# A change to a kernel

A Trainium2 kernel in Tile for eight cores. Each change is traced through the code before it is run; then its result is given, and at the end why.

## The inputs

From the reference program:

~~~python
kernel_name = 'mk_decoder_postln_d1_seqx_r8_bc095a'
~~~

The reference program's inputs, by name, type and shape, before any split over the cores:

~~~text
x: bfloat16 [8, 128, 256]
ctx_512: bfloat16 [8, 128, 64]
L0_attn_in_proj_w: bfloat16 [1024, 256]
L0_attn_conv_w: bfloat16 [512, 4]
L0_attn_x_proj_w: bfloat16 [160, 512]
L0_attn_dt_proj_w: bfloat16 [512, 128]
L0_attn_dt_proj_b: bfloat16 [512]
L0_attn_A_log: bfloat16 [512, 16]
L0_attn_D: bfloat16 [512]
L0_attn_out_proj_w: bfloat16 [256, 512]
L0_xattn_Wq: bfloat16 [2048, 256]
L0_xattn_w_kc_q: bfloat16 [16, 128, 192]
L0_xattn_w_kc_kv: bfloat16 [16, 128, 64]
L0_xattn_W_qr: bfloat16 [16, 192, 64]
L0_xattn_W_kr: bfloat16 [16, 64, 64]
L0_xattn_Wo: bfloat16 [256, 2048]
L0_ffn_w_up: bfloat16 [512, 256]
L0_ffn_w_down: bfloat16 [256, 512]
~~~

## The kernel

This version passes the check below.

~~~python
import ml_dtypes
import numpy as np
import concourse.bass as bass
from concourse import mybir
F32 = mybir.dt.float32
BF = mybir.dt.bfloat16
AF = mybir.ActivationFunctionType
OP = mybir.AluOpType
AX = mybir.AxisListType
bf16 = ml_dtypes.bfloat16
ALL8 = ("core_a", "core_b", "hbm")
EPS = 1e-5
MAGIC = 12582912.0
def input_shard_spec():
    return {
        "x": (None, ALL8, None),
        "L0_xattn_Wq": (ALL8, None),
        "L0_xattn_w_kc_q": (ALL8, None, None),
        "L0_xattn_w_kc_kv": (ALL8, None, None),
        "L0_xattn_W_qr": (ALL8, None, None),
        "L0_xattn_W_kr": (ALL8, None, None),
        "L0_xattn_Wo": (None, ALL8),
    }
def _rope(length, dim):
    inv = 1.0 / 10000.0 ** (np.arange(0, dim, 2, dtype=np.float32) / dim)
    f = np.arange(length, dtype=np.float32)[:, None] * inv[None, :]
    return np.repeat(np.sin(f), 2, axis=-1), np.repeat(np.cos(f), 2, axis=-1)
def _consts():
    ident = np.eye(128, dtype=np.float32)
    h = np.array([[1.0]])
    while h.shape[0] < 512:
        h = np.block([[h, h], [h, -h]])
    had = h.reshape(4, 128, 512).transpose(1, 0, 2)
    selc = np.zeros((16, 16, 128), np.float32)
    for n in range(16):
        selc[n, n] = 1.0
    selm = np.zeros((128, 8, 128), np.float32)
    for g in range(2):
        for l in range(8):
            selm[64 * g + l, l] = 1.0
    s, c = _rope(128, 192)
    lo = np.concatenate([np.arange(96), np.arange(32)])
    mid = np.arange(32, 96)
    own = [lo, lo + 96, np.concatenate([mid, mid + 96])]
    swp = [lo + 96, lo, np.concatenate([mid + 96, mid])]
    sgn = [np.ones(128), -np.ones(128), np.concatenate([np.ones(64), -np.ones(64)])]
    tabq = np.zeros((8, 128, 2, 3, 8, 16), np.float32)
    for r in range(8):
        sb, cb = s[16 * r:16 * r + 16], c[16 * r:16 * r + 16]
        for k in range(3):
            tabq[r, :, 0, k] = cb[:, own[k]].T[:, None, :]
            tabq[r, :, 1, k] = (sgn[k][None, :] * sb[:, swp[k]]).T[:, None, :]
    s, c = _rope(128, 64)
    sk = s.copy()
    sk[:, :32] = -s[:, :32]
    tabk = np.stack([c, sk], axis=1)
    return (ident.astype(bf16), had.astype(bf16), selc.astype(bf16), selm.astype(bf16),
            tabq.reshape(8 * 128, 768).astype(bf16), tabk.astype(bf16))
def kernel(tc, ins, outs):
    nc = tc.nc
    V, S, G, T = nc.vector, nc.scalar, nc.gpsimd, nc.tensor
    out = outs[0]
    x, ctx = ins["x"], ins["ctx_512"]
    c_ident, c_had, c_selc, c_selm, c_tabq, c_tabk = _consts()
    d_ident = nc.inline_tensor(c_ident, name="c_ident")
    d_had = nc.inline_tensor(c_had, name="c_had")
    d_selc = nc.inline_tensor(c_selc, name="c_selc")
    d_selm = nc.inline_tensor(c_selm, name="c_selm")
    d_tabq = nc.inline_tensor(c_tabq, name="c_tabq")
    d_tabk = nc.inline_tensor(c_tabk, name="c_tabk")
    with tc.sbuf_pool(name="w", bufs=1) as W, tc.sbuf_pool(name="s3", bufs=3) as S3, \
            tc.psum_pool(name="pm", bufs=6) as PM, tc.psum_pool(name="py", bufs=1) as PY, \
            tc.psum_pool(name="pb", bufs=1) as PB:
        def sb(name, shape, dt=BF, tag=None):
            return W.tile(shape, dt, name=name, tag=tag or name)
        def bank(dt=F32):
            return PM.tile([128, 512 if dt == F32 else 1024], dt, name="bank", tag="bank")
        def bgbank(dt=F32):
            return PB.tile([128, 512 if dt == F32 else 1024], dt, name="bgbank", tag="bgbank")
        wz = sb("wz", [128, 512])
        V.memset(wz[:], 0.0)
        xt = sb("xt", [128, 256])
        nc.sync.dma_start(xt[:], x[:, :, :].rearrange("l b d -> (l b) d"))
        ident = sb("ident", [128, 128])
        nc.scalar.dma_start(ident[:], d_ident[:, :])
        win = sb("win", [128, 8, 256])
        win_src = ins["L0_attn_in_proj_w"][:, :].rearrange("(c p) d -> p c d", p=128)
        nc.sync.dma_start(win[:, 0:4, :], win_src[:, 0:4, :])
        convw = sb("convw", [128, 4, 4])
        nc.scalar.dma_start(convw[:], ins["L0_attn_conv_w"][:, :].rearrange("(c p) k -> p c k", p=128))
        alog = sb("alog", [128, 4, 16])
        nc.scalar.dma_start(alog[:], ins["L0_attn_A_log"][:, :].rearrange("(c p) n -> p c n", p=128))
        nc.sync.dma_start(win[:, 4:8, :], win_src[:, 4:8, :])
        wx = sb("wx", [128, 512])
        nc.sync.dma_start(wx[:], ins["L0_attn_x_proj_w"][0:128, :])
        wdt = sb("wdt", [128, 4, 128])
        nc.sync.dma_start(wdt[:], ins["L0_attn_dt_proj_w"][:, :].rearrange("(c p) r -> p c r", p=128))
        biasw = sb("biasw", [128, 512])
        V.memset(biasw[:], 0.0)
        wxb = sb("wxb", [32, 512])
        nc.sync.dma_start(wxb[:], ins["L0_attn_x_proj_w"][128:160, :])
        nc.sync.dma_start(biasw[0:1, :], ins["L0_attn_dt_proj_b"][:].unsqueeze(0))
        wqr = sb("wqr", [96, 2, 2, 64])
        for hf in range(2):
            nc.sync.dma_start(wqr[:, hf], ins["L0_xattn_W_qr"][:, 96 * hf:96 * hf + 96, :].rearrange("g q r -> q g r"))
        wkr = sb("wkr", [64, 2, 64])
        nc.sync.dma_start(wkr[:], ins["L0_xattn_W_kr"][:, :, :].rearrange("g d r -> d g r"))
        wo = sb("wo", [128, 2, 256])
        nc.sync.dma_start(wo[:], ins["L0_xattn_Wo"][:, :].rearrange("(t p) k -> p t k", p=128))
        wq = sb("wq", [128, 2, 256])
        nc.sync.dma_start(wq[:], ins["L0_xattn_Wq"][:, :].rearrange("(g k) d -> k g d", g=2))
        wkq = sb("wkq", [128, 2, 192])
        nc.sync.dma_start(wkq[:], ins["L0_xattn_w_kc_q"][:, :, :].rearrange("g k q -> k g q"))
        wkv = sb("wkv", [128, 2, 64])
        nc.sync.dma_start(wkv[:], ins["L0_xattn_w_kc_kv"][:, :, :].rearrange("g k q -> k g q"))
        dvec = sb("dvec", [128, 4])
        nc.sync.dma_start(dvec[:], ins["L0_attn_D"][:].rearrange("(c p) -> p c", p=128))
        selc = sb("selc", [16, 16, 128])
        nc.sync.dma_start(selc[:], d_selc[:, :, :])
        wout = sb("wout", [128, 2, 512])
        nc.sync.dma_start(wout[:], ins["L0_attn_out_proj_w"][:, :].rearrange("(t p) d -> p t d", p=128))
        ctxt = sb("ctxt", [128, 8, 64])
        nc.sync.dma_start(ctxt[:], ctx[:, :, :].rearrange("l k d -> k l d"))
        tabk = sb("tabk", [128, 2, 64])
        nc.sync.dma_start(tabk[:], d_tabk[:, :, :])
        wup = sb("wup", [128, 4, 256])
        nc.sync.dma_start(wup[:], ins["L0_ffn_w_up"][:, :].rearrange("(t p) d -> p t d", p=128))
        wdn = sb("wdn", [128, 2, 512])
        nc.sync.dma_start(wdn[:], ins["L0_ffn_w_down"][:, :].rearrange("(t p) d -> p t d", p=128))
        tabq = sb("tabq", [128, 2, 384])
        pid = nc.sync.partition_id()
        nc.sync.dma_start(tabq[:].rearrange("p a c -> p (a c)"), d_tabq[bass.ds(pid * 128, 128), :])
        selm = sb("selm", [128, 8, 128])
        nc.sync.dma_start(selm[:], d_selm[:, :, :])
        had = sb("had", [128, 4, 512])
        nc.sync.dma_start(had[:], d_had[:, :, :])
        def warm(n, w=512, front=False):
            ps = PY.tile([128, 512], F32, name="psY", tag="psY") if front else bgbank()
            for _ in range(n):
                T.matmul(ps[:, 0:w], wz[:, 0:128], wz[:, 0:w], start=True, stop=True)
        def tpose(src, nblk, n=128, ps=None, o=0):
            ps = ps or bank(BF)
            for t in range(nblk):
                T.transpose(ps[:, o + t * n:o + t * n + n], src[:, t * 128:t * 128 + 128], ident[:])
            return ps
        def flat(t):
            return t.rearrange("p a b -> p (a b)")
        ET = mybir.EngineType
        order = tc.manual_schedule(engines={ET.PE, ET.DVE, ET.Activation, ET.Pool})
        order.__enter__()
        dum = sb("dum", [128, 1], F32)
        xpad = sb("xpad", [128, 4, 176])
        V.memset(xpad[:, :, 0:48], 0.0)
        xpal = sb("xpal", [128, 4, 176])
        V.memset(xpal[:, :, 0:48], 0.0)
        ones = sb("ones", [128, 128])
        V.memset(ones[:], 1.0)
        mhalf = sb("mhalf", [128, 1], F32)
        G.memset(mhalf[:], -0.5)
        onesf = sb("onesf", [128, 128], F32)
        G.memset(onesf[:], 1.0)
        magic = sb("magic", [128, 1], F32)
        G.memset(magic[:], MAGIC)
        qr0 = sb("qr0", [128, 2, 128])
        qr1 = sb("qr1", [128, 3, 64])
        krb = sb("krb", [128, 128])
        nm = [sb("nm%d" % lh, [128, 128]) for lh in range(2)]
        for t in (qr0, qr1, krb, nm[0], nm[1]):
            G.memset(t[:], 0.0)
        kv1 = sb("kv1", [128, 8, 80])
        G.memset(kv1[:, :, 64:80], 1.0)
        warm(7, front=True)
        aexp = sb("aexp", [128, 64], F32)
        xT = sb("xT", [128, 2, 128])
        winT = sb("winT", [128, 2, 2, 512])
        def win_transposed(half, t, e):
            ps = bank(BF)
            for c in range(4):
                T.transpose(ps[:, c * 128:c * 128 + 128], win[:, half * 4 + c, t * 128:t * 128 + 128], ident[:])
            if e is V:
                V.tensor_copy(winT[:, half, t], ps[:, 0:512])
            else:
                S.copy(winT[:, half, t], ps[:, 0:512])
        def in_proj(half):
            ps = bank()
            for c in range(4):
                for t in range(2):
                    T.matmul(ps[:, c * 128:c * 128 + 128], winT[:, half, t, c * 128:c * 128 + 128], xT[:, t, :],
                             start=(t == 0), stop=(t == 1))
            return ps
        cdiag = sb("cdiag", [128, 4, 4, 128])
        def conv_diag(e, c):
            e.tensor_tensor(cdiag[:, c], ident[:].unsqueeze(1).to_broadcast([128, 4, 128]),
                            convw[:, c, :].unsqueeze(2).to_broadcast([128, 4, 128]), OP.mult)
        adiag = sb("adiag", [128, 4, 16, 128])
        def a_diag(e, idx):
            for i in idx:
                e.tensor_scalar(adiag[:, i // 16, i % 16, :], ident[:], aexp[:, i:i + 1], -1.0, OP.mult, OP.mult)
        ps = tpose(xt, 2)
        V.tensor_copy(flat(xT[:]), ps[:, 0:256])
        for t in range(2):
            win_transposed(0, t, V if t == 0 else S)
        warm(2, front=True)
        S.activation(aexp[:], flat(alog[:]), AF.Exp)
        conv_diag(G, 3)
        conv_diag(V, 0)
        conv_diag(V, 1)
        a_diag(G, range(1, 56, 2))
        psx = in_proj(0)
        pxin = psx[:].rearrange("p (c t) -> p c t", c=4)
        S.copy(xpad[:, :, 48:176], pxin)
        conv_diag(V, 2)
        V.tensor_tensor(xpal[:, :, 48:176], pxin, xpad[:, :, 48:176], OP.subtract)
        psxc = bank()
        def conv(i, src):
            for c in range(4):
                for k in range(4):
                    T.matmul(psxc[:, c * 128:c * 128 + 128], cdiag[:, c, k, :], src[:, c, k * 16:k * 16 + 128],
                             start=(k == 0 and i == 0 and c == 0), stop=(k == 3 and i == 1), skip_group_check=True)
        win_transposed(1, 0, S)
        S.activation(dum[:], mhalf[:], AF.Silu)
        conv(0, xpad)
        win_transposed(1, 1, V)
        conv(1, xpal)
        wxT = sb("wxT", [128, 4, 160])
        a_diag(V, range(0, 12, 2))
        ps = bank(BF)
        for c in range(4):
            T.transpose(ps[:, c * 160:c * 160 + 128], wx[:, c * 128:c * 128 + 128], ident[:])
            T.transpose(ps[:, c * 160 + 128:c * 160 + 160], wxb[:, c * 128:c * 128 + 128], ident[0:32, 0:32])
        V.tensor_copy(flat(wxT[:]), ps[:, 0:640])
        psz = in_proj(1)
        wdtT = sb("wdtT", [128, 512])
        ps = tpose(flat(wdt[:]), 4)
        u = sb("u", [128, 4, 128])
        uf = sb("uf", [128, 4, 128], F32)
        ul = sb("ul", [128, 4, 128])
        S.activation(flat(u[:]), psxc[:], AF.Silu)
        S.activation(flat(uf[:]), psxc[:], AF.Silu)
        V.tensor_tensor(ul[:], uf[:], u[:], OP.subtract)
        V.tensor_copy(wdtT[:], ps[:, 0:512])
        send = sb("send", [128, 1536])
        every = sb("every", [128, 8, 1536])
        foldT = sb("foldT", [128, 768])
        wk = wkq[:].rearrange("p g (h q) -> p g h q", h=2)
        def fold_q(t):
            ps = bgbank()
            lq = wq[:, :, t * 128:t * 128 + 128]
            T.matmul(ps[:, 0:256].rearrange("p (h q) -> p h q", h=2)[:, :, 0:96], lq[:, 0], wk[:, 0],
                     start=True, stop=True, skip_group_check=True)
            T.matmul(ps[:, 0:256].rearrange("p (h q) -> p h q", h=2)[:, :, 96:128], lq[:, 1], wk[:, 1, :, 0:32],
                     start=False, stop=True, skip_group_check=True)
            T.matmul(ps[:, 256:384].rearrange("p (h q) -> p h q", h=2), lq[:, 1], wk[:, 1, :, 32:96],
                     start=False, stop=True, skip_group_check=True)
            return ps
        zs = sb("zs", [128, 4, 128])
        S.activation(flat(zs[:]), psz[:], AF.Silu)
        S.activation(dum[:], mhalf[:], AF.Softplus)
        psr = bank()
        psdt = bank()
        psbc = bank()
        for c in range(4):
            T.matmul(psr[:, 0:128], wxT[:, c, 0:128], u[:, c, :], start=(c == 0), stop=False)
        for c in range(4):
            T.matmul(psdt[:, c * 128:c * 128 + 128], biasw[:, c * 128:c * 128 + 128], ones[:], start=(c == 0), stop=False,
                     skip_group_check=True)
        for c in range(4):
            T.matmul(psbc[:, 0:16], u[:, c, :], wxT[:, c, 128:144], start=(c == 0), stop=(c == 3))
        for c in range(4):
            T.matmul(psr[:, 0:128], wxT[:, c, 0:128], ul[:, c, :], start=False, stop=(c == 3))
        for j in (1, 0):
            for i, src in enumerate((u, ul)):
                for c in range(4):
                    T.matmul(psbc[0:16, 128 + 128 * j:256 + 128 * j], wxT[:, c, 128 + 16 * j:144 + 16 * j], src[:, c, :],
                             start=(c == 0 and i == 0), stop=(c == 3 and i == 1))
        dtr = sb("dtr", [128, 128])
        V.tensor_copy(dtr[:], psr[:, 0:128])
        dtl = sb("dtl", [128, 128])
        V.tensor_tensor(dtl[:], psr[:, 0:128], dtr[:], OP.subtract)
        delta = sb("delta", [128, 4, 128])
        for i, src in enumerate((dtr, dtl)):
            for c in range(4):
                T.matmul(psdt[:, c * 128:c * 128 + 128], wdtT[:, c * 128:c * 128 + 128], src[:], start=False, stop=(i == 1),
                         skip_group_check=True)
        a_diag(V, range(12, 16, 2))
        cT = sb("cT", [16, 128])
        V.tensor_copy(cT[:], psbc[0:16, 256:384])
        btok = sb("btok", [128, 16])
        V.tensor_copy(btok[:], psbc[:, 0:16])
        bdiag = sb("bdiag", [128, 8, 16, 16])
        def b_diag(e, l):
            e.tensor_tensor(bdiag[:, l], btok[:].unsqueeze(2).to_broadcast([128, 16, 16]),
                            ident[:, l * 16:l * 16 + 16].unsqueeze(1).to_broadcast([128, 16, 16]), OP.mult)
        b_diag(V, 0)
        S.activation(flat(delta[:]), psdt[:], AF.Softplus)
        S.activation(dum[:], mhalf[:], AF.Exp)
        a_diag(V, range(16, 22, 2))
        du = sb("du", [128, 4, 128])
        V.tensor_tensor(du[:], delta[:], u[:], OP.mult)
        bcr = sb("bcr", [16, 256], F32)
        bcT = sb("bcT", [16, 128], F32)
        psft = PY.tile([128, 1024], BF, name="psYb", tag="psY")
        for hf in range(2):
            T.transpose(psft[:, hf * 96:hf * 96 + 96], wqr[:, hf].rearrange("q g r -> q (g r)"), ident[0:96, 0:96])
        T.transpose(psft[:, 192:256], wkr[:].rearrange("d g r -> d (g r)"), ident[0:64, 0:64])
        for g in range(2):
            for t in range(2):
                T.transpose(psft[:, 256 + g * 256 + t * 128:256 + g * 256 + t * 128 + 128],
                            wo[:, t, g * 128:g * 128 + 128], ident[:])
        cb = sb("cb", [128, 8, 16, 16])
        def c_bcast(q, e, ps):
            for j in range(4):
                T.matmul(ps[:, j * 128:j * 128 + 128], selc[:, q * 4 + j, :], cT[:], start=True, stop=True)
            dst = cb[:, :, q * 4:q * 4 + 4, :].rearrange("p l n b -> p n l b")
            src = ps[:].rearrange("p (n l b) -> p n l b", n=4, l=8)
            if e is S:
                S.copy(dst, src)
            else:
                V.tensor_copy(dst, src)
        LH = ((1, 4), (4, 8))
        dA = [[sb("dA%d%d" % (p, i), [128, b - a, 2, 16, 16]) for i, (a, b) in enumerate(LH)] for p in range(2)]
        def decay(i, k, ps=None):
            l0, l1 = LH[i]
            nt = 16 * (l1 - l0)
            p, c, q = k // 4, (k // 2) % 2, k % 2
            ps = ps or bank()
            for j in range(8):
                T.matmul(ps[:, j * nt:j * nt + nt], adiag[:, 2 * p + c, 8 * q + j, :],
                         delta[:, 2 * p + c, 16 * l0:16 * l1], start=True, stop=True)
            S.activation(dA[p][i][:, :, c, 8 * q:8 * q + 8, :].rearrange("p l n b -> p n l b"),
                         ps[:, 0:8 * nt].rearrange("p (n l b) -> p n l b", n=8, l=l1 - l0), AF.Exp)
        def pybank():
            return PY.tile([128, 512], F32, name="psY", tag="psY")
        YG = ((1, 3), (3, 5), (5, 7), (7, 8))
        pcs = [sb("pc%d" % i, [128, 4, 16, b - a, 16]) for i, (a, b) in enumerate(YG)]
        hps = [[None] * 8, [None] * 8]
        hsb = [[None] * 8, [None] * 8]
        prs = [[None] * 8, [None] * 8]
        duT = sb("duT", [128, 512])
        def dbu(p, l):
            ps = bank()
            for c in range(2):
                T.matmul(ps[:, c * 256:c * 256 + 256], duT[:, (2 * p + c) * 128:(2 * p + c) * 128 + 128],
                         bdiag[:, l].rearrange("p n b -> p (n b)"), start=(c == 0), stop=(l == 0 and c == 1),
                         skip_group_check=True)
            hps[p][l] = ps
        def carry(p, l):
            T.matmul(hps[p][l][:], ident[:], prs[p][l][:], start=False, stop=True, skip_group_check=True)
        def evac(p, l):
            h = S3.tile([128, 512], BF, name="h", tag="h%d" % p)
            S.copy(h[:], hps[p][l][:])
            hsb[p][l] = h
        def product(p, l):
            i = 0 if l < LH[0][1] else 1
            pr = S3.tile([128, 512], BF, name="pr", tag="pr%d" % p)
            src = hsb[p][l - 1] or hps[p][l - 1]
            V.tensor_tensor(pr[:], dA[p][i][:, l - LH[i][0]].rearrange("p c n b -> p (c n b)"), src[:], OP.mult)
            prs[p][l] = pr
        def ymul(p, l):
            yi = [k for k, (a, b) in enumerate(YG) if a <= l < b][0]
            for c in range(2):
                e = V if p == 0 or l >= 6 else G
                e.tensor_tensor(pcs[yi][:, 2 * p + c, :, l - YG[yi][0], :],
                                prs[p][l][:, c * 256:c * 256 + 256].rearrange("p (n b) -> p n b", n=16),
                                cb[:, l], OP.mult)
        def ysum(yi, ns):
            a, b = YG[yi]
            for n in ns:
                T.matmul(psY[:, :, a * 16:b * 16], ident[:], pcs[yi][:, :, n].rearrange("p c l b -> p c (l b)"),
                         start=(yi == 0 and n == 0), stop=(yi == 3 and n == 15), skip_group_check=True)
        ddiag = sb("ddiag", [128, 4, 128])
        dcb = sb("dcb", [128, 4, 128])
        woutT = sb("woutT", [128, 4, 256])
        wsum = sb("wsum", [128, 2], F32)
        wscr = sb("wscr", [128, 1024])
        kvc = sb("kvc", [128, 8, 64])
        kvs = sb("kvs", [128, 8, 64])
        def fold_m():
            ps = bgbank()
            qr1f = flat(qr1[:])
            for k, lhs in enumerate((qr0[:, 0], qr0[:, 1], qr1f[:, 0:128], qr1f[:, 64:192])):
                T.matmul(ps[:, k * 128:k * 128 + 128], lhs, krb[:], start=True, stop=True)
            S.copy(send[:, 768:1280], ps[:])
        def fold_v():
            ps = bgbank()
            for g in range(2):
                T.matmul(ps[64 * g:64 * g + 64, 0:256], wkv[:, g, :], foldT[:, g * 256 + 256:g * 256 + 512], start=True, stop=True)
            S.copy(send[:, 1280:1536], ps[:, 0:256])
        def fold_qs(t):
            ps = fold_q(t)
            S.copy(send[:, t * 384:t * 384 + 384], ps[:, 0:384])
        for k in range(2):
            decay(0, k)
        psd = tpose(flat(du[:]), 4)
        V.tensor_copy(duT[:], psd[:, 0:512])
        a_diag(V, range(22, 32, 2))
        for k in (2, 3):
            decay(0, k)
        S.copy(bcr[:], psbc[0:16, 128:384])
        dbu(0, 0)
        b_diag(G, 1)
        b_diag(G, 2)
        a_diag(V, range(32, 48, 2))
        decay(0, 4)
        decay(0, 5)
        product(0, 1)
        a_diag(V, range(48, 56, 2))
        a_diag(V, range(56, 64))
        decay(0, 6)
        decay(0, 7)
        dbu(1, 0)
        dbu(0, 1)
        carry(0, 1)
        S.copy(foldT[:], psft[:, 0:768])
        pq = foldT[:, 0:192].rearrange("p (h q) -> p h q", h=2)
        G.tensor_copy(qr0[0:64, :, 0:96], pq[0:64])
        G.tensor_copy(qr0[64:128, :, 96:128], pq[64:128, :, 0:32])
        G.tensor_copy(qr1[64:128, 0:2, :], pq[64:128, :, 32:96])
        G.tensor_copy(qr1[64:128, 2, :], pq[64:128, 0, 32:96])
        for g in range(2):
            G.tensor_copy(krb[64 * g:64 * g + 64, 64 * g:64 * g + 64], foldT[64 * g:64 * g + 64, 192:256])
        c_bcast(0, S, bgbank())
        product(1, 1)
        c_bcast(1, V, bgbank())
        dbu(1, 1)
        carry(1, 1)
        c_bcast(2, S, bank())
        c_bcast(3, V, bank())
        product(0, 2)
        for l in range(3, 7):
            b_diag(G, l)
        dbu(0, 2)
        carry(0, 2)
        dbu(1, 2)
        product(1, 2)
        carry(1, 2)
        ymul(0, 1)
        ymul(1, 1)
        decay(1, 0, bgbank())
        decay(1, 1, pybank())
        product(0, 3)
        decay(1, 2)
        dbu(0, 3)
        carry(0, 3)
        product(1, 3)
        decay(1, 3)
        dbu(1, 3)
        carry(1, 3)
        ymul(0, 2)
        ymul(1, 2)
        decay(1, 4, bgbank())
        decay(1, 5, pybank())
        decay(1, 6, bgbank())
        decay(1, 7)
        product(0, 4)
        dbu(0, 4)
        carry(0, 4)
        product(1, 4)
        dbu(1, 4)
        carry(1, 4)
        ymul(0, 3)
        fold_m()
        G.tensor_tensor(bcT[:], bcr[:, 0:128], bcr[:, 128:256], OP.mult)
        fold_v()
        fold_qs(0)
        fold_qs(1)
        ymul(1, 3)
        psY = PY.tile([128, 4, 128], F32, name="psY", tag="psY")
        ysum(0, range(0, 8))
        product(0, 5)
        dbu(0, 5)
        carry(0, 5)
        evac(0, 5)
        product(1, 5)
        dbu(1, 5)
        carry(1, 5)
        ymul(0, 4)
        ysum(0, range(8, 16))
        fold_gather = tc.collective(replica_groups=[list(range(8))], shared_outs=[every[:]], sems=1)
        cc = fold_gather.__enter__()
        (recv,) = cc.sems
        cc.remote_dma_broadcast_einops(every[:], send[:], remote_sem=recv, repeat="R p f -> S p R f")
        ymul(1, 4)
        product(0, 6)
        dbu(0, 6)
        carry(0, 6)
        evac(0, 6)
        product(1, 6)
        dbu(1, 6)
        carry(1, 6)
        ymul(0, 5)
        ymul(1, 5)
        G.tensor_tensor(ddiag[:], ident[:].unsqueeze(1).to_broadcast([128, 4, 128]),
                        dvec[:].unsqueeze(2).to_broadcast([128, 4, 128]), OP.mult)
        pscb = bgbank()
        T.matmul(pscb[:, 0:128], onesf[0:16, :], bcT[:], start=True, stop=True)
        product(0, 7)
        product(1, 7)
        ymul(0, 6)
        ymul(1, 6)
        ymul(0, 7)
        ymul(1, 7)
        V.tensor_tensor(dcb[:], du[:], pscb[:, 0:128].unsqueeze(1).to_broadcast([128, 4, 128]), OP.mult)
        ysum(1, range(16))
        for t in range(2):
            ps = bgbank(BF) if t else bank(BF)
            for c in range(4):
                T.transpose(ps[:, c * 128:c * 128 + 128], wout[:, t, c * 128:c * 128 + 128], ident[:])
            S.copy(woutT[:, :, t * 128:t * 128 + 128], ps[:, 0:512].rearrange("p (c k) -> p c k", c=4))
        S.activation(wscr[:], flat(wup[:]), AF.Abs, accum_out=wsum[:, 0:1])
        S.activation(wscr[:], flat(wdn[:]), AF.Abs, accum_out=wsum[:, 1:2])
        G.tensor_tensor(kvc[:], ctxt[:], tabk[:, 0:1, :].to_broadcast([128, 8, 64]), OP.mult)
        G.tensor_tensor(kvs[:, :, 0:32], ctxt[:, :, 32:64], tabk[:, 1:2, 0:32].to_broadcast([128, 8, 32]), OP.mult)
        G.tensor_tensor(kvs[:, :, 32:64], ctxt[:, :, 0:32], tabk[:, 1:2, 32:64].to_broadcast([128, 8, 32]), OP.mult)
        G.tensor_tensor(kv1[:, :, 0:64], kvc[:], kvs[:], OP.add)
        cc.wait_inc(recv, 16, acquire=[every[:]])
        fold_gather.__exit__(None, None, None)
        for c in range(4):
            T.matmul(psY[:, c, :], ddiag[:, c, :], u[:, c, :], start=False, stop=False, skip_group_check=True)
        T.matmul(flat(psY[:]), ident[:], flat(dcb[:]), start=False, stop=False, skip_group_check=True)
        ysum(2, range(16))
        ysum(3, range(16))
        yg = sb("yg", [128, 4, 128])
        for k in range(2):
            V.tensor_tensor(yg[:, 2 * k:2 * k + 2], psY[:, 2 * k:2 * k + 2], zs[:, 2 * k:2 * k + 2], OP.mult)
        def layernorm(src, dst, name):
            st = sb(name + "st", [128, 6], F32)
            mv = sb(name + "mv", [128, 2], F32)
            V.bn_stats(st[:], src)
            V.bn_aggr(mv[:], st[:])
            ve = sb(name + "ve", [128, 1], F32)
            rstd = sb(name + "rs", [128, 1], F32)
            V.tensor_scalar(ve[:], mv[:, 1:2], EPS, None, OP.add)
            G.tensor_tensor(rstd[:], ve[:], mhalf[:], OP.pow)
            V.tensor_scalar(dst, src, mv[:, 0:1], rstd[:], OP.subtract, OP.mult)
        pso = bank()
        T.matmul(pso[:, 0:256], ident[:], xt[:], start=True, stop=False)
        for c in range(4):
            T.matmul(pso[:, 0:256], yg[:, c, :], woutT[:, c, :], start=False, stop=(c == 3))
        kvT = sb("kvT", [128, 8, 128])
        for lh in range(2):
            ps = bank(BF)
            for j in range(4):
                for g in range(2):
                    T.transpose(ps[64 * g:64 * g + 64, j * 128:j * 128 + 128], kv1[:, lh * 4 + j, 0:64], ident[:])
            S.copy(flat(kvT[:, lh * 4:lh * 4 + 4]), ps[:, 0:512])
        pss = bank()
        T.matmul(pss[:, 0:2], onesf[:], wsum[:], start=True, stop=True)
        warm(3)
        x1 = sb("x1", [128, 256])
        layernorm(pso[:, 0:256], x1[:], "l1")
        ps = tpose(x1, 2)
        x1T = sb("x1T", [128, 2, 128])
        V.tensor_copy(flat(x1T[:]), ps[:, 0:256])
        wsc = sb("wsc", [128, 2], F32)
        V.tensor_scalar(wsc[:], pss[:, 0:2], 1.0 / 131072.0, EPS, OP.mult, OP.max)
        thr = sb("thr", [128, 2], F32)
        nthr = sb("nthr", [128, 2], F32)
        V.tensor_scalar(thr[:], wsc[:], 0.5, None, OP.mult)
        V.tensor_scalar(nthr[:], wsc[:], -0.5, None, OP.mult)
        tern = []
        for i, w in enumerate((wup, wdn)):
            wf = flat(w[:])
            qa = sb("qa%d" % i, [128, 1024])
            qb = sb("qb%d" % i, [128, 1024], tag="qbt")
            G.tensor_scalar(qa[:], wf, thr[:, i:i + 1], None, OP.is_gt)
            G.tensor_scalar(qb[:], wf, nthr[:, i:i + 1], None, OP.is_lt)
            G.tensor_tensor(qa[:], qa[:], qb[:], OP.subtract)
            tern.append(qa)
        qkvT = sb("qkvT", [128, 8, 8, 16])
        qcs = [None] * 8
        psks = [None, None]
        def q_big(r):
            ps = bank()
            for k in range(3):
                for t in range(2):
                    T.matmul(ps[:, k * 128:k * 128 + 128], every[:, r, t * 384 + k * 128:t * 384 + k * 128 + 128],
                             x1T[:, t, :], start=(t == 0), stop=(t == 1))
            qb = S3.tile([128, 384], BF, name="qb")
            S.copy(qb[:], ps[:, 0:384])
            qc = S3.tile([128, 384], BF, name="qc")
            V.tensor_tensor(qc[:], qb[:], tabq[:, 0], OP.mult)
            qs = S3.tile([128, 384], BF, name="qs")
            V.tensor_tensor(qs[:], qb[:], tabq[:, 1], OP.mult)
            qcs[r] = (qc, qs)
        def q_key(r):
            half, hp = r // 4, r % 4
            if hp == 0:
                psks[half] = PY.tile([128, 512], F32, name="psY", tag="psY") if half == 0 else bgbank()
            qc, qs = qcs[r]
            terms = ((qc, 0, 0), (qc, 1, 1), (qc, 2, 2), (qs, 0, 1), (qs, 1, 0), (qs, 2, 3))
            for i, (src, k, m) in enumerate(terms):
                T.matmul(psks[half][:, hp * 128:hp * 128 + 128], every[:, r, 768 + m * 128:768 + m * 128 + 128],
                         src[:, k * 128:k * 128 + 128], start=(i == 0), stop=(i == 5))
            if hp == 3:
                S.copy(qkvT[:, :, half * 4:half * 4 + 4, :].rearrange("p l a b -> p a l b"),
                       psks[half][:].rearrange("p (a l b) -> p a l b", a=4, l=8))
        q_big(0)
        q_big(1)
        for r in range(8):
            if r + 2 < 8:
                q_big(r + 2)
            q_key(r)
        nmT = [sb("nmT%d" % lh, [128, 128]) for lh in range(2)]
        def row_scores(lh):
            pr2 = [bank(), bank()]
            for j in range(4):
                l = lh * 4 + j
                for g in range(2):
                    T.matmul(pr2[g][:, j * 128:j * 128 + 128], qkvT[64 * g:64 * g + 64, l].rearrange("p a b -> p (a b)"),
                             kvT[64 * g:64 * g + 64, l, :], start=True, stop=True)
            return pr2
        def row_max(lh, g, ps):
            V.tensor_reduce(nm[lh][:, 64 * g + lh * 4:64 * g + lh * 4 + 4], ps[:].rearrange("p (l k) -> p l k", l=4),
                            AX.X, OP.max, negate=True)
        def key_scores(lh):
            pr2 = [bank(), bank()]
            for j in range(4):
                l = lh * 4 + j
                for g in range(2):
                    T.matmul(pr2[g][:, j * 128:j * 128 + 128], kvT[64 * g:64 * g + 64, l, :],
                             qkvT[64 * g:64 * g + 64, l].rearrange("p a b -> p (a b)"), start=(j == 0), stop=False,
                             skip_group_check=True)
            return pr2
        def less_max(lh, pr2):
            for j in range(4):
                l = lh * 4 + j
                for g in range(2):
                    T.matmul(pr2[g][:, j * 128:j * 128 + 128], selm[64 * g:64 * g + 64, l, :], nmT[lh][64 * g:64 * g + 64, :],
                             start=False, stop=True, skip_group_check=True)
            for g in range(2):
                S.activation(flat(pT[:, g, lh * 4:lh * 4 + 4, :]), pr2[g][:], AF.Exp)
        pT = sb("pT", [128, 2, 8, 128], tag="pc0")
        rows = [row_scores(0), row_scores(1)]
        keys = [key_scores(0)]
        row_max(0, 0, rows[0][0])
        row_max(0, 1, rows[0][1])
        row_max(1, 0, rows[1][0])
        keys.append(key_scores(1))
        ps = tpose(nm[0], 1, ps=bgbank(BF))
        V.tensor_copy(nmT[0][:], ps[:, 0:128])
        row_max(1, 1, rows[1][1])
        less_max(0, keys[0])
        ps = tpose(nm[1], 1, ps=PY.tile([128, 1024], BF, name="psYb", tag="psY"))
        V.tensor_copy(nmT[1][:], ps[:, 0:128])
        less_max(1, keys[1])
        ctxr = sb("ctxr", [128, 8, 2, 64], tag="pc3")
        rsum = sb("rsum", [128, 4, 4], F32)
        ctxn = sb("ctxn", [128, 8, 8, 16], tag="pc2")
        pvs = []
        def ctx_norm(i):
            V.tensor_tensor(ctxr[:, (i // 2) * 4:(i // 2) * 4 + 4, i % 2, :], pvs[i][:, :, 0:64],
                            rsum[:, i, :].unsqueeze(2).to_broadcast([128, 4, 64]), OP.mult)
        def ctx_t(lh):
            ps = bgbank(BF)
            for j in range(4):
                T.transpose(ps[:, j * 128:j * 128 + 128], ctxr[:, lh * 4 + j].rearrange("p g d -> p (g d)"), ident[:])
            dst = ctxn[:, :, lh * 4:lh * 4 + 4, :].rearrange("p a l b -> p l a b")
            src = ps[:, 0:512].rearrange("p (l a b) -> p l a b", l=4, a=8)
            if lh:
                V.tensor_copy(dst, src)
            else:
                S.copy(dst, src)
        for i in range(4):
            ps = bank()
            pv = ps[:, 0:260].rearrange("p (l k) -> p l k", l=4)
            for j in range(4):
                l = (i // 2) * 4 + j
                T.matmul(pv[:, j, :], pT[:, i % 2, l, :], kv1[:, l, 0:65], start=True, stop=True)
            pvs.append(pv)
            warm(1, front=True)
            V.reciprocal(rsum[:, i, :], pv[:, :, 64])
            if i == 3:
                ctx_t(0)
            ctx_norm(i)
        ctx_t(1)
        pso = bank()
        T.matmul(pso[:, 0:256], ident[:], x1[:], start=True, stop=False)
        for r in range(8):
            T.matmul(pso[:, 0:256], ctxn[:, r].rearrange("p l b -> p (l b)"), every[:, r, 1280:1536], start=False, stop=(r == 7))
        wT = []
        for i in range(2):
            nt, nj = (4, 2) if i == 0 else (2, 4)
            wt = sb("wT%d" % i, [128, nj, nt * 128])
            ps = bank(BF)
            for j in range(nj):
                for t in range(nt):
                    o = j * nt * 128 + t * 128
                    T.transpose(ps[:, o:o + 128], tern[i][:, t * nj * 128 + j * 128:t * nj * 128 + j * 128 + 128], ident[:])
            S.copy(flat(wt[:]), ps[:])
            wT.append(wt)
        wupT, wdnT = wT
        x2 = sb("x2", [128, 256])
        layernorm(pso[:, 0:256], x2[:], "l2")
        ps = tpose(x2, 2)
        x2T = sb("x2T", [128, 2, 128])
        V.tensor_copy(flat(x2T[:]), ps[:, 0:256])
        psf = bank()
        for j in range(2):
            T.matmul(psf[:, 0:256], x2T[:, j, :], had[:, j, 0:256], start=(j == 0), stop=(j == 1))
        warm(5)
        m1 = sb("m1", [128, 4], F32)
        V.tensor_reduce(m1[:, 0:1], psf[:, 0:256], AX.X, OP.max, apply_absolute_value=True)
        V.tensor_scalar(m1[:, 1:2], m1[:, 0:1], 16.0 * EPS, 1.0 / 127.0, OP.max, OP.mult)
        V.reciprocal(m1[:, 2:3], m1[:, 1:2])
        tq = sb("tq", [128, 256], F32)
        V.tensor_scalar(tq[:], psf[:, 0:256], m1[:, 2:3], MAGIC, OP.mult, OP.add)
        q1 = sb("q1", [128, 256])
        V.tensor_scalar(q1[:], tq[:], MAGIC, 127.0, OP.subtract, OP.min)
        cs = sb("cs", [128, 4], F32)
        G.tensor_scalar(cs[:, 0:1], m1[:, 1:2], wsc[:, 0:1], 1.0 / 16.0, OP.mult, OP.mult)
        G.tensor_tensor(cs[:, 1:2], cs[:, 0:1], cs[:, 0:1], OP.mult)
        G.tensor_scalar(cs[:, 2:3], cs[:, 1:2], 1.0 / float(np.sqrt(512.0)), None, OP.mult)
        G.tensor_scalar(cs[:, 3:4], cs[:, 2:3], 127.0, None, OP.mult)
        ps = tpose(q1, 2)
        q1T = sb("q1T", [128, 2, 128])
        V.tensor_scalar(flat(q1T[:]), ps[:, 0:256], -127.0, None, OP.max)
        rl = sb("rl", [128, 512], F32, tag="uf")
        r2 = sb("r2", [128, 4, 128])
        for k in range(2):
            psh = bank()
            for f in range(2):
                for j in range(2):
                    o = (2 * k + f) * 128
                    T.matmul(psh[:, f * 128:f * 128 + 128], wupT[:, j, o:o + 128], q1T[:, j, :], start=(j == 0), stop=(j == 1))
            S.activation(rl[:, 256 * k:256 * k + 256], psh[:, 0:256], AF.Relu)
            V.tensor_tensor(flat(r2[:, 2 * k:2 * k + 2]), rl[:, 256 * k:256 * k + 256], rl[:, 256 * k:256 * k + 256], OP.mult)
        warm(2)
        psy = [bank(), bank()]
        for f in range(4):
            for k in range(2):
                T.matmul(psy[k][:, 0:256], r2[:, f, :], had[:, f, 256 * k:256 * k + 256], start=(f == 0), stop=(f == 3))
        warm(6)
        mx = sb("mx", [128, 2], F32)
        for k in range(2):
            V.tensor_reduce(mx[:, k:k + 1], psy[k][:, 0:256], AX.X, OP.max, apply_absolute_value=True)
        mm = sb("mm", [128, 1], F32)
        V.tensor_tensor(mm[:], mx[:, 0:1], mx[:, 1:2], OP.max)
        me = sb("me", [128, 1], F32)
        V.tensor_scalar(me[:], mm[:], cs[:, 2:3], EPS, OP.mult, OP.max)
        mr = sb("mr", [128, 1], F32)
        V.reciprocal(mr[:], me[:])
        msc = sb("msc", [128, 1], F32)
        V.tensor_tensor(msc[:], mr[:], cs[:, 3:4], OP.mult)
        osc = sb("osc", [128, 1], F32)
        G.tensor_scalar(osc[:], me[:], wsc[:, 1:2], 1.0 / 127.0, OP.mult, OP.mult)
        ty = sb("ty", [128, 512], F32, tag="wscr")
        q2 = sb("q2", [128, 512])
        S.activation(ty[:, 256:512], psy[1][:, 0:256], AF.Identity, bias=magic[:], scale=msc[:])
        V.tensor_scalar(ty[:, 0:256], psy[0][:, 0:256], msc[:], MAGIC, OP.mult, OP.add)
        q2T = sb("q2T", [128, 4, 128])
        for k in range(2):
            V.tensor_scalar(q2[:, 256 * k:256 * k + 256], ty[:, 256 * k:256 * k + 256], MAGIC, 127.0, OP.subtract, OP.min)
        for k in range(2):
            ps = tpose(q2[:, 256 * k:256 * k + 256], 2)
            V.tensor_scalar(flat(q2T[:, 2 * k:2 * k + 2]), ps[:, 0:256], -127.0, None, OP.max)
        psd = bank()
        for f in range(4):
            T.matmul(psd[:, 0:256], q2T[:, f, :], wdnT[:, f, :], start=(f == 0), stop=(f == 3))
        x3 = sb("x3", [128, 256], F32)
        V.scalar_tensor_tensor(x3[:], psd[:, 0:256], osc[:], x2[:], OP.mult, OP.add)
        mine = sb("mine", [128, 256])
        layernorm(x3[:], mine[:], "l3")
        order.__exit__(None, None, None)
        gat = sb("gat", [64, 16, 256])
        with tc.collective(replica_groups=[list(range(8))], shared_outs=[gat[:]], sems=1) as cc:
            (recv,) = cc.sems
            cc.remote_dma_broadcast_einops(gat[:], mine[:], remote_sem=recv, repeat="R (l b) d -> S (l R) b d", sizes={"l": 8})
            cc.wait_inc(recv, 16, acquire=[gat[:]])
        flat_out = out[:, :, :].rearrange("l (r b) d -> (l r) b d", r=8)
        nc.sync.dma_start(flat_out[0:32], gat[0:32])
        nc.scalar.dma_start(flat_out[32:64], gat[32:64])
~~~

## The check

Each version is built for the chip and then run in the instruction-level simulator with its race detector on. The run must end, and the outputs must be finite and agree with the reference within bounds. A version can fail by a data race, a semaphore race, a deadlock, NaN or inf, wrong values, a read of memory that it has not written, or a refusal by the build. The simulator fills memory that was never written with NaN and refuses most reads of bytes that still belong to an earlier tile. Tile gives a tile its slot at its first write; tiles of one tag take their slots in the order in which the code first writes them, while other ready work may be reordered; a deadlock over slots is found when the kernel is built.

## Change 1, to the kernel above

~~~diff
--- before.py
+++ after.py
@@ -97,8 +97,9 @@
         nc.sync.dma_start(wdt[:], ins["L0_attn_dt_proj_w"][:, :].rearrange("(c p) r -> p c r", p=128))
         biasw = sb("biasw", [128, 512])
         V.memset(biasw[:], 0.0)
-        wxb = sb("wxb", [32, 512])
-        nc.sync.dma_start(wxb[:], ins["L0_attn_x_proj_w"][128:160, :])
+        wxb = sb("wxb", [128, 512])
+        V.memset(wxb[:], 0.0)
+        nc.sync.dma_start(wxb[0:32, :], ins["L0_attn_x_proj_w"][128:160, :])
         nc.sync.dma_start(biasw[0:1, :], ins["L0_attn_dt_proj_b"][:].unsqueeze(0))
         wqr = sb("wqr", [96, 2, 2, 64])
         for hf in range(2):
@@ -164,6 +165,8 @@
         qr0 = sb("qr0", [128, 2, 128])
         qr1 = sb("qr1", [128, 3, 64])
         krb = sb("krb", [128, 128])
+        nident = sb("nident", [128, 128])
+        G.tensor_scalar(nident[:], ident[:], -1.0, None, OP.mult)
         nm = [sb("nm%d" % lh, [128, 128]) for lh in range(2)]
         for t in (qr0, qr1, krb, nm[0], nm[1]):
             G.memset(t[:], 0.0)
@@ -181,11 +184,11 @@
                 V.tensor_copy(winT[:, half, t], ps[:, 0:512])
             else:
                 S.copy(winT[:, half, t], ps[:, 0:512])
-        def in_proj(half):
+        def in_proj(half, cs=range(4)):
             ps = bank()
-            for c in range(4):
+            for c in cs:
                 for t in range(2):
-                    T.matmul(ps[:, c * 128:c * 128 + 128], winT[:, half, t, c * 128:c * 128 + 128], xT[:, t, :],
+                    T.matmul(ps[:, (c - cs[0]) * 128:(c - cs[0]) * 128 + 128], winT[:, half, t, c * 128:c * 128 + 128], xT[:, t, :],
                              start=(t == 0), stop=(t == 1))
             return ps
         cdiag = sb("cdiag", [128, 4, 4, 128])
@@ -196,6 +199,9 @@
         def a_diag(e, idx):
             for i in idx:
                 e.tensor_scalar(adiag[:, i // 16, i % 16, :], ident[:], aexp[:, i:i + 1], -1.0, OP.mult, OP.mult)
+        def a_diag_act(idx):
+            for i in idx:
+                S.activation(adiag[:, i // 16, i % 16, :], nident[:], AF.Copy, scale=aexp[:, i:i + 1])
         ps = tpose(xt, 2)
         V.tensor_copy(flat(xT[:]), ps[:, 0:256])
         for t in range(2):
@@ -206,45 +212,58 @@
         conv_diag(V, 0)
         conv_diag(V, 1)
         a_diag(G, range(1, 56, 2))
-        psx = in_proj(0)
-        pxin = psx[:].rearrange("p (c t) -> p c t", c=4)
-        S.copy(xpad[:, :, 48:176], pxin)
+        psxs = [in_proj(0, (0, 1)), in_proj(0, (2, 3))]
+        psxc = [bank(), bank()]
+        def split_x(h):
+            pxin = psxs[h][:, 0:256].rearrange("p (c t) -> p c t", c=2)
+            S.copy(xpad[:, 2 * h:2 * h + 2, 48:176], pxin)
+            V.tensor_tensor(xpal[:, 2 * h:2 * h + 2, 48:176], pxin, xpad[:, 2 * h:2 * h + 2, 48:176], OP.subtract)
+        def conv(h, i, src):
+            for c in range(2):
+                for k in range(4):
+                    T.matmul(psxc[h][:, c * 128:c * 128 + 128], cdiag[:, 2 * h + c, k, :],
+                             src[:, 2 * h + c, k * 16:k * 16 + 128],
+                             start=(k == 0 and i == 0 and c == 0), stop=(k == 3 and i == 1), skip_group_check=True)
+        split_x(0)
         conv_diag(V, 2)
-        V.tensor_tensor(xpal[:, :, 48:176], pxin, xpad[:, :, 48:176], OP.subtract)
-        psxc = bank()
-        def conv(i, src):
-            for c in range(4):
-                for k in range(4):
-                    T.matmul(psxc[:, c * 128:c * 128 + 128], cdiag[:, c, k, :], src[:, c, k * 16:k * 16 + 128],
-                             start=(k == 0 and i == 0 and c == 0), stop=(k == 3 and i == 1), skip_group_check=True)
-        win_transposed(1, 0, S)
+        split_x(1)
         S.activation(dum[:], mhalf[:], AF.Silu)
-        conv(0, xpad)
-        win_transposed(1, 1, V)
-        conv(1, xpal)
+        conv(0, 0, xpad)
+        conv(0, 1, xpal)
+        win_transposed(1, 0, V)
+        a_diag(V, range(0, 6, 2))
+        conv(1, 0, xpad)
+        conv(1, 1, xpal)
         wxT = sb("wxT", [128, 4, 160])
-        a_diag(V, range(0, 12, 2))
-        ps = bank(BF)
-        for c in range(4):
-            T.transpose(ps[:, c * 160:c * 160 + 128], wx[:, c * 128:c * 128 + 128], ident[:])
-            T.transpose(ps[:, c * 160 + 128:c * 160 + 160], wxb[:, c * 128:c * 128 + 128], ident[0:32, 0:32])
-        V.tensor_copy(flat(wxT[:]), ps[:, 0:640])
-        psz = in_proj(1)
-        wdtT = sb("wdtT", [128, 512])
-        ps = tpose(flat(wdt[:]), 4)
         u = sb("u", [128, 4, 128])
         uf = sb("uf", [128, 4, 128], F32)
         ul = sb("ul", [128, 4, 128])
-        S.activation(flat(u[:]), psxc[:], AF.Silu)
-        S.activation(flat(uf[:]), psxc[:], AF.Silu)
-        V.tensor_tensor(ul[:], uf[:], u[:], OP.subtract)
+        def silu_u(h):
+            S.activation(flat(u[:, 2 * h:2 * h + 2]), psxc[h][:, 0:256], AF.Silu)
+            S.activation(flat(uf[:, 2 * h:2 * h + 2]), psxc[h][:, 0:256], AF.Silu)
+        def low_u(h):
+            V.tensor_tensor(ul[:, 2 * h:2 * h + 2], uf[:, 2 * h:2 * h + 2], u[:, 2 * h:2 * h + 2], OP.subtract)
+        silu_u(0)
+        a_diag_act(range(40, 44, 2))
+        win_transposed(1, 1, V)
+        ps = bank(BF)
+        for c in range(4):
+            T.transpose(ps[:, c * 256:c * 256 + 128], wx[:, c * 128:c * 128 + 128], ident[:])
+            T.transpose(ps[:, c * 256 + 128:c * 256 + 256], wxb[:, c * 128:c * 128 + 128], ident[:])
+        low_u(0)
+        V.tensor_copy(wxT[:], ps[:].rearrange("p (c k) -> p c k", c=4)[:, :, 0:160])
+        silu_u(1)
+        a_diag_act(range(44, 46, 2))
+        psz = in_proj(1)
+        low_u(1)
+        wdtT = sb("wdtT", [128, 512])
+        ps = tpose(flat(wdt[:]), 4)
         V.tensor_copy(wdtT[:], ps[:, 0:512])
         send = sb("send", [128, 1536])
         every = sb("every", [128, 8, 1536])
         foldT = sb("foldT", [128, 768])
         wk = wkq[:].rearrange("p g (h q) -> p g h q", h=2)
-        def fold_q(t):
-            ps = bgbank()
+        def fold_q(t, ps):
             lq = wq[:, :, t * 128:t * 128 + 128]
             T.matmul(ps[:, 0:256].rearrange("p (h q) -> p h q", h=2)[:, :, 0:96], lq[:, 0], wk[:, 0],
                      start=True, stop=True, skip_group_check=True)
@@ -256,6 +275,10 @@
         zs = sb("zs", [128, 4, 128])
         S.activation(flat(zs[:]), psz[:], AF.Silu)
         S.activation(dum[:], mhalf[:], AF.Softplus)
+        a_diag(V, range(6, 12, 2))
+        a_diag_act(range(46, 50, 2))
+        bcr = sb("bcr", [16, 256], F32)
+        bcT = sb("bcT", [16, 128], F32)
         psr = bank()
         psdt = bank()
         psbc = bank()
@@ -268,11 +291,6 @@
             T.matmul(psbc[:, 0:16], u[:, c, :], wxT[:, c, 128:144], start=(c == 0), stop=(c == 3))
         for c in range(4):
             T.matmul(psr[:, 0:128], wxT[:, c, 0:128], ul[:, c, :], start=False, stop=(c == 3))
-        for j in (1, 0):
-            for i, src in enumerate((u, ul)):
-                for c in range(4):
-                    T.matmul(psbc[0:16, 128 + 128 * j:256 + 128 * j], wxT[:, c, 128 + 16 * j:144 + 16 * j], src[:, c, :],
-                             start=(c == 0 and i == 0), stop=(c == 3 and i == 1))
         dtr = sb("dtr", [128, 128])
         V.tensor_copy(dtr[:], psr[:, 0:128])
         dtl = sb("dtl", [128, 128])
@@ -282,7 +300,13 @@
             for c in range(4):
                 T.matmul(psdt[:, c * 128:c * 128 + 128], wdtT[:, c * 128:c * 128 + 128], src[:], start=False, stop=(i == 1),
                          skip_group_check=True)
-        a_diag(V, range(12, 16, 2))
+        for j in (1, 0):
+            for i, src in enumerate((u, ul)):
+                for c in range(4):
+                    T.matmul(psbc[0:16, 128 + 128 * j:256 + 128 * j], wxT[:, c, 128 + 16 * j:144 + 16 * j], src[:, c, :],
+                             start=(c == 0 and i == 0), stop=(c == 3 and i == 1))
+        a_diag(V, range(12, 22, 2))
+        S.copy(bcr[:], psbc[0:16, 128:384])
         cT = sb("cT", [16, 128])
         V.tensor_copy(cT[:], psbc[0:16, 256:384])
         btok = sb("btok", [128, 16])
@@ -291,15 +315,12 @@
         def b_diag(e, l):
             e.tensor_tensor(bdiag[:, l], btok[:].unsqueeze(2).to_broadcast([128, 16, 16]),
                             ident[:, l * 16:l * 16 + 16].unsqueeze(1).to_broadcast([128, 16, 16]), OP.mult)
-        b_diag(V, 0)
         S.activation(flat(delta[:]), psdt[:], AF.Softplus)
         S.activation(dum[:], mhalf[:], AF.Exp)
-        a_diag(V, range(16, 22, 2))
         du = sb("du", [128, 4, 128])
         V.tensor_tensor(du[:], delta[:], u[:], OP.mult)
-        bcr = sb("bcr", [16, 256], F32)
-        bcT = sb("bcT", [16, 128], F32)
-        psft = PY.tile([128, 1024], BF, name="psYb", tag="psY")
+        b_diag(V, 0)
+        psft = bgbank(BF)
         for hf in range(2):
             T.transpose(psft[:, hf * 96:hf * 96 + 96], wqr[:, hf].rearrange("q g r -> q (g r)"), ident[0:96, 0:96])
         T.transpose(psft[:, 192:256], wkr[:].rearrange("d g r -> d (g r)"), ident[0:64, 0:64])
@@ -375,42 +396,60 @@
         wscr = sb("wscr", [128, 1024])
         kvc = sb("kvc", [128, 8, 64])
         kvs = sb("kvs", [128, 8, 64])
-        def fold_m():
-            ps = bgbank()
+        def fold_m(ps):
             qr1f = flat(qr1[:])
             for k, lhs in enumerate((qr0[:, 0], qr0[:, 1], qr1f[:, 0:128], qr1f[:, 64:192])):
                 T.matmul(ps[:, k * 128:k * 128 + 128], lhs, krb[:], start=True, stop=True)
             S.copy(send[:, 768:1280], ps[:])
-        def fold_v():
-            ps = bgbank()
+        def fold_v(ps):
             for g in range(2):
                 T.matmul(ps[64 * g:64 * g + 64, 0:256], wkv[:, g, :], foldT[:, g * 256 + 256:g * 256 + 512], start=True, stop=True)
             S.copy(send[:, 1280:1536], ps[:, 0:256])
-        def fold_qs(t):
-            ps = fold_q(t)
+        def fold_qs(t, ps):
+            ps = fold_q(t, ps)
             S.copy(send[:, t * 384:t * 384 + 384], ps[:, 0:384])
+        a_diag_act(range(50, 60, 2))
         for k in range(2):
             decay(0, k)
         psd = tpose(flat(du[:]), 4)
         V.tensor_copy(duT[:], psd[:, 0:512])
-        a_diag(V, range(22, 32, 2))
         for k in (2, 3):
             decay(0, k)
-        S.copy(bcr[:], psbc[0:16, 128:384])
         dbu(0, 0)
         b_diag(G, 1)
         b_diag(G, 2)
-        a_diag(V, range(32, 48, 2))
+        a_diag(V, range(22, 40, 2))
+        a_diag(V, (60, 62, 57, 59, 61, 63))
         decay(0, 4)
         decay(0, 5)
         product(0, 1)
-        a_diag(V, range(48, 56, 2))
-        a_diag(V, range(56, 64))
         decay(0, 6)
         decay(0, 7)
         dbu(1, 0)
         dbu(0, 1)
         carry(0, 1)
+        c_bcast(0, S, pybank())
+        product(1, 1)
+        c_bcast(1, V, bank())
+        dbu(1, 1)
+        carry(1, 1)
+        c_bcast(2, S, bank())
+        product(0, 2)
+        c_bcast(3, V, bank())
+        decay(1, 0, pybank())
+        for l in range(3, 7):
+            b_diag(G, l)
+        dbu(0, 2)
+        carry(0, 2)
+        product(1, 2)
+        dbu(1, 2)
+        decay(1, 1)
+        carry(1, 2)
+        ymul(0, 1)
+        ymul(1, 1)
+        decay(1, 2)
+        dbu(0, 3)
+        decay(1, 3, pybank())
         S.copy(foldT[:], psft[:, 0:768])
         pq = foldT[:, 0:192].rearrange("p (h q) -> p h q", h=2)
         G.tensor_copy(qr0[0:64, :, 0:96], pq[0:64])
@@ -419,52 +458,30 @@
         G.tensor_copy(qr1[64:128, 2, :], pq[64:128, 0, 32:96])
         for g in range(2):
             G.tensor_copy(krb[64 * g:64 * g + 64, 64 * g:64 * g + 64], foldT[64 * g:64 * g + 64, 192:256])
-        c_bcast(0, S, bgbank())
-        product(1, 1)
-        c_bcast(1, V, bgbank())
-        dbu(1, 1)
-        carry(1, 1)
-        c_bcast(2, S, bank())
-        c_bcast(3, V, bank())
-        product(0, 2)
-        for l in range(3, 7):
-            b_diag(G, l)
-        dbu(0, 2)
-        carry(0, 2)
-        dbu(1, 2)
-        product(1, 2)
-        carry(1, 2)
-        ymul(0, 1)
-        ymul(1, 1)
-        decay(1, 0, bgbank())
-        decay(1, 1, pybank())
         product(0, 3)
-        decay(1, 2)
-        dbu(0, 3)
         carry(0, 3)
         product(1, 3)
-        decay(1, 3)
         dbu(1, 3)
+        decay(1, 4, bgbank())
         carry(1, 3)
         ymul(0, 2)
         ymul(1, 2)
-        decay(1, 4, bgbank())
         decay(1, 5, pybank())
-        decay(1, 6, bgbank())
-        decay(1, 7)
+        decay(1, 6)
+        decay(1, 7, bgbank())
+        dbu(0, 4)
         product(0, 4)
-        dbu(0, 4)
         carry(0, 4)
+        ymul(0, 3)
+        ymul(1, 3)
+        dbu(1, 4)
         product(1, 4)
-        dbu(1, 4)
         carry(1, 4)
-        ymul(0, 3)
-        fold_m()
+        fold_m(bgbank())
         G.tensor_tensor(bcT[:], bcr[:, 0:128], bcr[:, 128:256], OP.mult)
-        fold_v()
-        fold_qs(0)
-        fold_qs(1)
-        ymul(1, 3)
+        fold_v(bank())
+        fold_qs(0, bank())
+        fold_qs(1, bgbank())
         psY = PY.tile([128, 4, 128], F32, name="psY", tag="psY")
         ysum(0, range(0, 8))
         product(0, 5)
@@ -476,11 +493,11 @@
         carry(1, 5)
         ymul(0, 4)
         ysum(0, range(8, 16))
+        ymul(1, 4)
         fold_gather = tc.collective(replica_groups=[list(range(8))], shared_outs=[every[:]], sems=1)
         cc = fold_gather.__enter__()
         (recv,) = cc.sems
         cc.remote_dma_broadcast_einops(every[:], send[:], remote_sem=recv, repeat="R p f -> S p R f")
-        ymul(1, 4)
         product(0, 6)
         dbu(0, 6)
         carry(0, 6)
~~~

### Trace

1. Hunks in order.
- `wxb` grows from 32 to 128 partitions, with a DVE memset and a DMA into rows 0-31.
- `nident` is new (bf16, 256 B per partition) and written by Pool.
- `in_proj` takes a tuple `cs`.
- `a_diag_act` is new and writes `adiag` on ScalarE.
- Input projection and conv are split into halves: `psxs[0..1]` and `psxc[0..1]`, tag `bank`. SiLU and `low_u` are halved, and the `wx` transposes move to a 256-column pitch.
- `fold_q`, `fold_m`, `fold_v` and `fold_qs` take a bank argument.
- `bcr` and `bcT` move up, the two `psbc` groups move after `psdt`, and `psft` moves from PY to PB.
- The `a_diag` calls are redistributed over DVE and ACT.
- The scan's order of `decay`, `c_bcast`, `dbu`, `ymul` and folds changes, as do its banks (`pybank`, `bgbank`, `bank`).
- `ymul(1, 4)` moves before the gather.

2. `wxb`. `V.memset(wxb[:], 0.0)` writes all 128 rows, then the DMA overwrites rows 0-31, and Tile orders the two. The transpose writes `ps[:, c * 256 + 128:c * 256 + 256]`; for c=3 this ends at column 1024 of a 1024-column bf16 bank. The copy takes columns 0:160 of each 256 into `wxT` [128,4,160], so the shapes match and columns 128-159 hold the 32 real rows. Closed.

3. `nident` and `a_diag_act`. `G.tensor_scalar(nident[:], ident[:], -1.0, None, OP.mult)` uses only SBUF operands on Pool. The activation computes Copy(nident * aexp) = -aexp on the diagonal, the same value `a_diag` gives. The Trainium skill, ScalarE: Activation LUTs, allows a [128,1] pointer scale and puts copy in every table set. `aexp` is written by the earlier Exp. The growth of 256 B is small. Closed.

4. Halved projection. `in_proj(0, (2, 3))` writes columns 0:128 and 128:256, since `cs[0]` is 2. `split_x(1)` reads 0:256 as two blocks into `xpad[:, 2:4]`. Conv starts once per bank, at c=0, k=0, i=0; c=1 finds clear bits and overwrites, then accumulates. `conv_diag(V, 2)` and `conv_diag(G, 3)` precede `conv(1, ...)`. `silu_u(h)` reads `psxc[h]` after both of its conv passes. Closed.

5. Does moving the `psbc` groups harm the bank? The j=1 and j=0 groups each start in quadrant 0 of `psbc` after the columns 0:16 group has ended. `first_mm` clears bits, not data, and no group is left open. `S.copy(bcr[:], psbc[0:16, 128:384])` follows both groups. Closed.

6. PB and PY. `psft = bgbank(BF)` holds PB until `S.copy(foldT[:], psft[:, 0:768])`. Between them the PSUM requests are `bank()` and `pybank()` only; `c_bcast(0, S, pybank())`, `decay(1, 0, pybank())` and `decay(1, 3, pybank())` are each drained by the ACT instruction that the same call emits. The next PB tile is `decay(1, 4, bgbank())`, after the foldT copy. `psY` follows `decay(1, 5, pybank())`. No cycle.

7. The six `bank` slots. First-write order starts: xt, two win halves, `psxs0`, `psxs1`, `psxc0`, win(1,0), `psxc1`, win(1,1), wx, psz, wdt, psr, psdt, psbc. `psxs0` and `psxs1` are last read in `split_x`; `psxc0` is last read in `silu_u(0)`, emitted before win(1,1).

In the scan, at `dbu(0, 1)` the earlier tiles are dbu(0,0), decay(0,4) to (0,7) and dbu(1,0). The four decay tiles are read by Exp instructions already emitted, so slots return. Later, at `dbu(0, 3)`, the held ones are hps[0][2] and hps[1][2] plus short-lived decay banks. At `dbu(1, 4)`, hps[0][4], hps[1][3] and hps[1][4] are held. Never more than six wait on later code. Closed.

8. Is every `adiag` block written somewhere? Pool: odd 1..55. DVE: 0-4, 6-10, 12-20, 22-38 (even), then 60, 62, 57, 59, 61, 63. ACT: 40, 42; 44; 46, 48; 50-58. All 64 indices appear once, so the set is complete. Completeness does not give the order, which needs its own step.

9. Is each block written before `decay` reads it? `decay(0, k)` has p=k//4, c=(k//2)%2, q=k%2 and reads `adiag[:, 2 * p + c, 8 * q + j, :]`, that is indices 8k to 8k+7.
- k=0 reads 0-7, k=1 reads 8-15. Evens 0-14 are written by `a_diag(V, range(0, 6, 2))`, `range(6, 12, 2)` and `range(12, 22, 2)`; odds come from Pool. Closed for these two.
- k=2 reads 16-23. Evens 16, 18, 20 are written by `range(12, 22, 2)`, whose last index is 20. Who writes 22?
- k=3 reads 24-31. Who writes 24, 26, 28, 30?

10. The code after the change runs: `a_diag_act(range(50, 60, 2))`, `decay(0, 0)`, `decay(0, 1)`, the `psd` transposes, the `duT` copy, `for k in (2, 3): decay(0, k)`, `dbu(0, 0)`, two `b_diag(G, ...)`, and only then `a_diag(V, range(22, 40, 2))`. The removed `a_diag(V, range(22, 32, 2))` stood before that loop. No other line writes even indices 22-30. `decay(0, 2)` at j=6 thus reads `adiag[:, 1, 6, :]`, and `decay(0, 3)` reads index 24 and on, before any write to those bytes in program order.

11. Could the later write be ordered in front? Tile takes dependencies from the access history as the code issues them. When the matmul for index 22 is traced there is no prior writer of those 128 columns, so there is no read-after-write edge. The later DVE write is write-after-read and waits for the matmul. PE is also under `manual_schedule`, so the read keeps its place among PE's instructions. `adiag` is allocated once, under its own tag, so nothing earlier filled it. The bytes are fill.

12. Remaining decays: `decay(0, 4)` needs 32-39, `(0, 5)` 40-47, `(0, 6)` 48-55, `(0, 7)` 56-63; all writers stand before `decay(0, 4)`. The second half rereads the same blocks after that. Only k=2 and k=3 at `decay(0, ...)` are exposed.

13. Other moved reads. `product(0, 3)` comes after `carry(0, 2)`. `product(0, 4)` follows `decay(1, 0..3)` and `product(1, 4)` follows `decay(1, 4..7)`. `fold_m` follows the Pool copies into `qr0`, `qr1` and `krb`. `bcr` is written before `bcT`. For the `pr` ring of three, `product(0, 4)` reuses the slot of `prs[0][1]`, read by `ymul(0, 1)` earlier. `ymul(1, 4)` has its `prs` from `product(1, 4)`. Closed.

14. Weighing. No build or slot fault appears. The first certain fault on every schedule is the matmul operand at `adiag` index 22, read while unwritten, followed by 24-30. NaN in `dA` would be its consequence, carried on into `product(0, 1)`, so a report as NaN is the nearest alternative. The forecast is a read of never-written memory.

Verdict before the run: it reads memory that it has not written, or goes out of bounds (chance of passing: 3 in 100).

### Result

The version read memory that it had not written, or went out of bounds.

~~~text
concourse.bass_interp.WorkerFailure: Worker process crashed during simulation: 1 (exit code 1), 2 (exit code 1), 3 (exit code 1), 4 (exit code 1), 5 (exit code 1), 6 (exit code 1), 7 (exit code 1), 8 (exit code 1)
Worker 1 raised RuntimeError: Attempt to read data for sbuf tensor adiag_208 (id: 50) accessed memory that's uninitialized
(The other workers' errors are in this exception's `raised`, and on stderr.)
~~~

## Trying a fix

Steps 9 to 11 found it. The uninitialized `adiag_208` is `adiag`, read by `decay(0, 2)` and `decay(0, 3)` at even indices 22 to 30. The DVE writer of those five blocks must stand before that loop; the later call keeps 32 to 38.

~~~diff
--- before.py
+++ after.py
@@ -414,4 +414,5 @@
         psd = tpose(flat(du[:]), 4)
         V.tensor_copy(duT[:], psd[:, 0:512])
+        a_diag(V, range(22, 32, 2))
         for k in (2, 3):
             decay(0, k)
@@ -419,5 +420,5 @@
         b_diag(G, 1)
         b_diag(G, 2)
-        a_diag(V, range(22, 40, 2))
+        a_diag(V, range(32, 40, 2))
         a_diag(V, (60, 62, 57, 59, 61, 63))
         decay(0, 4)
~~~

All 64 blocks are still written once, and each now has its writer before its first `decay`: 22 to 30 before `decay(0, 2)`, 32 to 38 before `decay(0, 4)`. No tile or byte is added, and the moved DVE work needs only `ident` and `aexp`. The remaining risk is a fault the stopped run hid, in the new scan order or its banks; a recount of the PM, PB and PY slots found none. Chance of passing: 90 in 100.

The patched version passed the check.

The run confirms that the moved writer ends the uninitialized read and that the later order and banks pass; no chip ran it. The patch cures the fault and gives up only the later place of five DVE writes. "must stand before that loop" holds for 22 alone: 24 to 30 are first read by `decay(0, 3)`, so they could stand between the loop's two calls. `a_diag_act` ahead of the loop is another place.

## Why change 1 failed

The deciding rule comes from the code and from how Tile tracks accesses: a read traced before any write of its bytes gets no edge to the later write, which has to wait for the read instead. Before the change, `a_diag(V, range(22, 32, 2))` stood ahead of `for k in (2, 3)` and protected these reads. The message gives no index; 22 is likely the first met.

A chip, not run, would multiply by leftover SBUF bytes and carry wrong decays into the scan.

The trace in hindsight. Steps 9 and 10 decided it, and step 11 rightly ruled out that the later write could be ordered in front. The three banks that step 7 counts as held at `dbu(1, 4)` match the code. The build, which change 1 itself passed, settles the slot questions of steps 6 and 7.

To carry over. When a change redistributes and moves calls that fill one buffer by index, check for each reader that its whole index range is written above it, not merely that every index is written somewhere.
